# A change to a kernel

A Trainium2 kernel in Tile. Each change is traced through the code before it is run; then its result is given, and at the end why.

## The inputs

From the reference program:

~~~python
kernel_name = 'mk_seq_preln_d1_jaxref_r4_e4cb5b'
~~~

The reference program's inputs, by name, type and shape:

~~~text
L0_attn_x: float32 [8, 1024, 256]
L0_attn_ln1_g: float32 [256]
L0_attn_ln1_b: float32 [256]
L0_attn_ln2_g: float32 [256]
L0_attn_ln2_b: float32 [256]
L0_attn_Wr: float32 [256, 256]
L0_attn_Ww: float32 [256, 256]
L0_attn_Wk: float32 [256, 256]
L0_attn_Wv: float32 [256, 256]
L0_attn_Wo: float32 [256, 256]
L0_attn_time_decay: float32 [256]
L0_attn_time_first: float32 [256]
L0_attn_Wkey: float32 [1024, 256]
L0_attn_Wval: float32 [256, 1024]
L0_attn_Wrec: float32 [256, 256]
L0_ffn_expert_sel: float32 [32, 256]
L0_ffn_keys: float32 [32, 256, 128]
L0_ffn_values: float32 [32, 128, 256]
~~~

## The kernel

This version passes the check below.

~~~python
from contextlib import ExitStack
import concourse.bass as bass
import concourse.tile as tile
from concourse import mybir
from concourse._compat import with_exitstack
from concourse.masks import make_identity
F32 = mybir.dt.float32
AF = mybir.ActivationFunctionType
ALU = mybir.AluOpType
P = 128
EPS = 1e-5
WKV_EPS = 1e-8
TOP = 4
PAD = 4
@with_exitstack
def rwkv_then_gated_experts(
    ctx: ExitStack,
    tc: tile.TileContext,
    x: bass.AP,
    cols: bass.AP,
    w_att: bass.AP,
    w_key: bass.AP,
    w_val: bass.AP,
    w_sel: bass.AP,
    keys: bass.AP,
    values: bass.AP,
    out: bass.AP,
):
    nc = tc.nc
    B, S, D = x.shape
    F = w_key.shape[-1]
    NE = keys.shape[1]
    KC = D // P
    FC = F // P
    TB = 512
    NT = TB // P
    NB = S // TB
    const = ctx.enter_context(tc.tile_pool(name="const", bufs=1))
    p1 = ctx.enter_context(tc.tile_pool(name="p1", bufs=1))
    p2 = ctx.enter_context(tc.tile_pool(name="p2", bufs=2))
    p3 = ctx.enter_context(tc.tile_pool(name="p3", bufs=3))
    PSUM = bass.MemoryType.PSUM
    ps_a = ctx.enter_context(tc.tile_pool(name="ps_a", bufs=3, space=PSUM))
    ps_h = ctx.enter_context(tc.tile_pool(name="ps_h", bufs=2, space=PSUM))
    ps_o = ctx.enter_context(tc.tile_pool(name="ps_o", bufs=3, space=PSUM))
    blocks = [(b, n) for b in range(B) for n in range(NB)]
    def load(i):
        b, n = blocks[i]
        xt = p2.tile([P, NT, D], F32, tag="x", name=f"x_{i}")
        nc.sync.dma_start(out=xt, in_=x[b, n * TB : (n + 1) * TB, :].rearrange("(t p) d -> p t d", p=P))
        return xt
    loaded = {0: load(0)}
    ident = const.tile([P, P], F32, name="ident")
    make_identity(nc, ident)
    nhalf = const.tile([P, NT], F32, name="nhalf")
    nc.gpsimd.memset(nhalf, -0.5)
    csb = const.tile([P, 5, KC], F32, name="csb")
    nc.scalar.dma_start(out=csb, in_=cols)
    att = const.tile([P, 6, KC, D], F32, name="att")
    for m in range(6):
        nc.scalar.dma_start(out=att[:, m], in_=w_att[m].rearrange("(c p) e -> p c e", p=P))
    wkey = const.tile([P, KC, F], F32, name="wkey")
    nc.sync.dma_start(out=wkey, in_=w_key.rearrange("(c p) f -> p c f", p=P))
    wval = const.tile([P, FC, D], F32, name="wval")
    nc.sync.dma_start(out=wval, in_=w_val.rearrange("(c p) d -> p c d", p=P))
    wsel = const.tile([P, KC, NE], F32, name="wsel")
    nc.scalar.dma_start(out=wsel, in_=w_sel.rearrange("(c p) e -> p c e", p=P))
    EG = 4
    ksb, vsb = [], []
    for g in range(NE // EG):
        kt = const.tile([P, EG, KC, P], F32, name=f"ksb_{g}")
        nc.sync.dma_start(out=kt, in_=keys[:, g * EG : (g + 1) * EG])
        vt = const.tile([P, EG, D], F32, name=f"vsb_{g}")
        nc.scalar.dma_start(out=vt, in_=values[:, g * EG : (g + 1) * EG])
        ksb.append(kt)
        vsb.append(vt)
    W_R, W_W, W_K, W_V, W_O, W_REC = range(6)
    ones = const.tile([P, TB], F32, name="ones")
    nc.gpsimd.memset(ones, 1.0)
    edec = const.tile([P, KC], F32, name="edec")
    nc.scalar.activation(edec, csb[:, 4, :], AF.Exp)
    decay = const.tile([P, KC, TB], F32, name="decay")
    for c in range(KC):
        nc.vector.tensor_scalar(decay[:, c, :], ones, edec[:, c : c + 1], None, ALU.mult)
    def norm(src, dst, i, k):
        mv = p2.tile([P, NT, 2], F32, tag="mv", name=f"mv_{i}_{k}")
        for t in range(NT):
            st = p3.tile([P, 6], F32, tag="st", name=f"st_{i}_{k}_{t}")
            nc.vector.bn_stats(st, src[:, t, :])
            nc.vector.bn_aggr(mv[:, t, :], st)
        ve = p2.tile([P, NT], F32, tag="ve", name=f"ve_{i}_{k}")
        nc.gpsimd.tensor_scalar(ve, mv[:, :, 1], EPS, None, ALU.add)
        rs = p2.tile([P, NT], F32, tag="rs", name=f"rs_{i}_{k}")
        nc.gpsimd.tensor_tensor(rs, ve, nhalf, ALU.pow)
        for t in range(NT):
            nc.vector.tensor_scalar(
                dst[:, t, :], src[:, t, :], mv[:, t, 0:1], rs[:, t : t + 1], ALU.subtract, ALU.mult
            )
    def transposed(src, c, i, k):
        ps = ps_a.tile([P, TB], F32, tag="a", name=f"tr_{i}_{k}_{c}")
        for t in range(NT):
            nc.tensor.transpose(ps[:, t * P : (t + 1) * P], src[:, t, c * P : (c + 1) * P], ident)
        return ps
    def project(w, rhs, i, k):
        ps = ps_a.tile([P, TB], F32, tag="a", name=f"pj_{i}_{k}")
        for c in range(KC):
            nc.tensor.matmul(ps, w(c), rhs[:, c, :], start=(c == 0), stop=(c == KC - 1))
        return ps
    state = {}
    ready = {}
    def front(i):
        b, n = blocks[i]
        xt = loaded.pop(i)
        if i + 1 < len(blocks):
            loaded[i + 1] = load(i + 1)
        xa = p1.tile([P, NT, D], F32, tag="xa", name=f"xa_{i}")
        norm(xt, xa, i, "a")
        yield
        xn = p1.tile([P, NT, D], F32, tag="xn", name=f"xn1_{i}")
        norm(xa, xn, i, "b")
        yield
        yield
        xT = p1.tile([P, KC, TB], F32, tag="xT", name=f"xT1_{i}")
        for c in range(KC):
            ps = transposed(xn, c, i, "b")
            nc.scalar.activation(
                xT[:, c, :], ps, AF.Identity, bias=csb[:, 1, c : c + 1], scale=csb[:, 0, c : c + 1]
            )
            yield
        num = p2.tile([P, KC, TB], F32, tag="num", name=f"num_{i}")
        den = p2.tile([P, KC, TB], F32, tag="den", name=f"den_{i}")
        rw = p1.tile([P, KC, TB], F32, tag="rw", name=f"rw_{i}")
        last = state.get("last") if n else None
        for c in range(KC):
            es = slice(c * P, (c + 1) * P)
            ps = project(lambda k: att[:, W_W, k, es], xT, i, f"w{c}")
            ek = p2.tile([P, TB], F32, tag="ek", name=f"ek_{i}_{c}")
            nc.scalar.activation(ek, ps, AF.Exp)
            yield
            ps = project(lambda k: att[:, W_K, k, es], xT, i, f"k{c}")
            nc.vector.tensor_tensor(ek, ps, ek, ALU.subtract)
            nc.scalar.activation(ek, ek, AF.Exp)
            yield
            ps = project(lambda k: att[:, W_V, k, es], xT, i, f"v{c}")
            ev = p2.tile([P, TB], F32, tag="ev", name=f"ev_{i}_{c}")
            nc.vector.tensor_tensor(ev, ps, ek, ALU.mult)
            yield
            ps = project(lambda k: att[:, W_R, k, es], xT, i, f"r{c}")
            er = p2.tile([P, TB], F32, tag="er", name=f"er_{i}_{c}")
            nc.scalar.activation(er, ps, AF.Exp, scale=-1.0)
            num0 = last[0][:, c, TB - 1 : TB] if last else 0.0
            den0 = last[1][:, c, TB - 1 : TB] if last else 0.0
            nc.vector.tensor_tensor_scan(num[:, c, :], decay[:, c, :], ev, num0, ALU.mult, ALU.add)
            nc.vector.tensor_tensor_scan(den[:, c, :], decay[:, c, :], ek, den0, ALU.mult, ALU.add)
            yield
            rc = rw[:, c, :]
            nc.vector.tensor_scalar(rc, den[:, c, :], WKV_EPS, None, ALU.add)
            nc.vector.scalar_tensor_tensor(rc, er, 1.0, rc, ALU.add, ALU.mult)
            nc.vector.reciprocal(rc, rc)
            nc.gpsimd.tensor_tensor(rc, num[:, c, :], rc, ALU.mult)
            yield
        state["last"] = (num, den)
        yield
        yield
        for h in range(NT // 2):
            ps = ps_a.tile([P, 2, D], F32, tag="a", name=f"tm_{i}_{h}")
            for j in range(2):
                t = 2 * h + j
                for c in range(KC):
                    nc.tensor.matmul(
                        ps[:, j, :],
                        rw[:, c, t * P : (t + 1) * P],
                        att[:, W_O, c, :],
                        start=(c == 0),
                        stop=(c == KC - 1),
                    )
            half = xa[:, 2 * h : 2 * h + 2, :]
            nc.vector.tensor_tensor(half, ps, half, ALU.add)
            yield
        xn = p1.tile([P, NT, D], F32, tag="xn", name=f"xn2_{i}")
        norm(xa, xn, i, "c")
        nc.gpsimd.tensor_tensor(xt, xt, xa, ALU.add)
        yield
        yield
        xT = p1.tile([P, KC, TB], F32, tag="xT", name=f"xT2_{i}")
        for c in range(KC):
            ps = transposed(xn, c, i, "c")
            nc.scalar.activation(
                xT[:, c, :], ps, AF.Identity, bias=csb[:, 3, c : c + 1], scale=csb[:, 2, c : c + 1]
            )
            yield
        k2 = p1.tile([P, FC, TB], F32, tag="k2", name=f"k2_{i}")
        for f in range(FC):
            ps = project(lambda k: wkey[:, k, f * P : (f + 1) * P], xT, i, f"f{f}")
            rk = p2.tile([P, TB], F32, tag="rk", name=f"rk_{i}_{f}")
            nc.scalar.activation(rk, ps, AF.Relu)
            nc.gpsimd.tensor_tensor(k2[:, f, :], rk, rk, ALU.mult)
            yield
        acc = p2.tile([P, NT, D], F32, tag="acc", name=f"acc_{i}")
        for h in range(NT // 2):
            ps = ps_a.tile([P, 2, D], F32, tag="a", name=f"rec_{i}_{h}")
            for j in range(2):
                t = 2 * h + j
                for c in range(KC):
                    nc.tensor.matmul(
                        ps[:, j, :],
                        xT[:, c, t * P : (t + 1) * P],
                        att[:, W_REC, c, :],
                        start=(c == 0),
                        stop=(c == KC - 1),
                    )
            sg = p2.tile([P, 2, D], F32, tag="sg", name=f"sg_{i}_{h}")
            nc.scalar.activation(sg, ps, AF.Exp, scale=-1.0)
            nc.vector.tensor_scalar(sg, sg, 1.0, None, ALU.add)
            nc.vector.reciprocal(sg, sg)
            yield
            ps = ps_a.tile([P, 2, D], F32, tag="a", name=f"cm_{i}_{h}")
            for j in range(2):
                t = 2 * h + j
                for f in range(FC):
                    nc.tensor.matmul(
                        ps[:, j, :],
                        k2[:, f, t * P : (t + 1) * P],
                        wval[:, f, :],
                        start=(f == 0),
                        stop=(f == FC - 1),
                    )
            nc.vector.tensor_tensor(sg, ps, sg, ALU.mult)
            nc.gpsimd.tensor_tensor(acc[:, 2 * h : 2 * h + 2, :], sg, xt[:, 2 * h : 2 * h + 2, :], ALU.add)
            yield
        xn = p1.tile([P, NT, D], F32, tag="xn", name=f"xn3_{i}")
        norm(acc, xn, i, "d")
        yield
        yield
        xT = p2.tile([P, KC, TB], F32, tag="xm", name=f"xm_{i}")
        for c in range(KC):
            nc.scalar.copy(xT[:, c, :], transposed(xn, c, i, "d"))
            yield
        ps = ps_a.tile([P, NT, NE], F32, tag="a", name=f"lg_{i}")
        for t in range(NT):
            for c in range(KC):
                nc.tensor.matmul(
                    ps[:, t, :],
                    xT[:, c, t * P : (t + 1) * P],
                    wsel[:, c, :],
                    start=(c == 0),
                    stop=(c == KC - 1),
                )
        el = p2.tile([P, NT, NE], F32, tag="el", name=f"el_{i}")
        nc.scalar.activation(el, ps, AF.Exp, scale=-1.0)
        e2 = p2.tile([P, NT, NE], F32, tag="e2", name=f"e2_{i}")
        nc.vector.tensor_scalar(e2, el, 1.0, None, ALU.add)
        ga = p2.tile([P, NT, NE + PAD], F32, tag="ga", name=f"ga_{i}")
        nc.gpsimd.memset(ga[:, :, NE:], -1.0)
        nc.vector.reciprocal(ga[:, :, :NE], e2)
        m8 = p2.tile([P, NT, 8], F32, tag="m8", name=f"m8_{i}")
        rp = p2.tile([P, NT, NE + PAD], F32, tag="rp", name=f"rp_{i}")
        for t in range(NT):
            nc.vector.max(m8[:, t, :], ga[:, t, :])
        nc.vector.memset(m8[:, :, TOP:], -1.0)
        for t in range(NT):
            nc.vector.match_replace(rp[:, t, :], m8[:, t, :], ga[:, t, :], 0.0)
        gf = p2.tile([P, NT, NE], F32, tag="gf", name=f"gf_{i}")
        nc.vector.tensor_tensor(gf, ga[:, :, :NE], rp[:, :, :NE], ALU.subtract)
        ready[i] = (xT, gf, acc)
        yield
    def expert(i, e):
        xT = ready[i][0]
        kt, s = ksb[e // EG], e % EG
        ph = ps_h.tile([P, TB], F32, tag="h", name=f"ph_{i}_{e}")
        for c in range(KC):
            nc.tensor.matmul(ph, kt[:, s, c, :], xT[:, c, :], start=(c == 0), stop=(c == KC - 1))
        hs = p3.tile([P, TB], F32, tag="hs", name=f"hs_{i}_{e}")
        nc.scalar.activation(hs, ph, AF.Relu)
        return hs
    def expert_out(i, e, hs):
        _, gf, acc = ready[i]
        vt, s = vsb[e // EG], e % EG
        for h in range(NT // 2):
            po = ps_o.tile([P, 2, D], F32, tag="o", name=f"po_{i}_{e}_{h}")
            for j in range(2):
                t = 2 * h + j
                nc.tensor.matmul(po[:, j, :], hs[:, t * P : (t + 1) * P], vt[:, s, :], start=True, stop=True)
            for j in range(2):
                t = 2 * h + j
                nc.vector.scalar_tensor_tensor(
                    acc[:, t, :], po[:, j, :], gf[:, t, e : e + 1], acc[:, t, :], ALU.mult, ALU.add
                )
    for _ in front(0):
        pass
    for i, (b, n) in enumerate(blocks):
        ahead = front(i + 1) if i + 1 < len(blocks) else iter(())
        hs = expert(i, 0)
        for e in range(NE):
            nxt = expert(i, e + 1) if e + 1 < NE else None
            next(ahead, None)
            expert_out(i, e, hs)
            next(ahead, None)
            hs = nxt
        nc.sync.dma_start(
            out=out[b, n * TB : (n + 1) * TB, :].rearrange("(t p) d -> p t d", p=P), in_=ready.pop(i)[2]
        )
        for _ in ahead:
            pass
def kernel(
    L0_attn_x, L0_attn_ln1_g, L0_attn_ln1_b, L0_attn_ln2_g, L0_attn_ln2_b, L0_attn_Wr, L0_attn_Ww,
    L0_attn_Wk, L0_attn_Wv, L0_attn_Wo, L0_attn_time_decay, L0_attn_time_first, L0_attn_Wkey,
    L0_attn_Wval, L0_attn_Wrec, L0_ffn_expert_sel, L0_ffn_keys, L0_ffn_values,
):
    import numpy as np
    import concourse.bacc as bacc
    from concourse.bass_utils import run_bass_kernel_spmd
    a = np.asarray
    x = a(L0_attn_x)
    D = x.shape[-1]
    vectors = (L0_attn_ln1_g, L0_attn_ln1_b, L0_attn_ln2_g, L0_attn_ln2_b, L0_attn_time_decay)
    weights = (L0_attn_Wr, L0_attn_Ww, L0_attn_Wk, L0_attn_Wv, L0_attn_Wo, L0_attn_Wrec)
    keys = a(L0_ffn_keys)
    NE, _, ES = keys.shape
    given = {
        "x": x,
        "cols": np.stack([a(v) for v in vectors]).reshape(len(vectors), D // P, P).transpose(2, 0, 1),
        "w_att": np.stack([a(w).T for w in weights]),
        "w_key": a(L0_attn_Wkey).T,
        "w_val": a(L0_attn_Wval).T,
        "w_sel": a(L0_ffn_expert_sel).T,
        "keys": keys.reshape(NE, D // P, P, ES).transpose(2, 0, 1, 3),
        "values": a(L0_ffn_values).transpose(1, 0, 2),
    }
    nc = bacc.Bacc("TRN2", target_bir_lowering=False, num_devices=1)
    arrays, args = {}, []
    for name, v in given.items():
        v = np.ascontiguousarray(v)
        arrays[f"in_{name}"] = v
        args.append(nc.dram_tensor(f"in_{name}", v.shape, mybir.dt.from_np(v.dtype), kind="ExternalInput").ap())
    args.append(nc.dram_tensor("out_0", x.shape, F32, kind="ExternalOutput").ap())
    with tile.TileContext(nc) as tc:
        rwkv_then_gated_experts(tc, *args)
    r = run_bass_kernel_spmd(nc, [arrays], core_ids=[0])
    return r.results[0]["out_0"]
~~~

## The check

Each version is built for the chip and then run in the instruction-level simulator with its race detector on. The run must end, and the outputs must be finite and agree with the reference within bounds. A version can fail by a data race, a semaphore race, a deadlock, NaN or inf, wrong values, a read of memory that it has not written, or a refusal by the build. The simulator fills memory that was never written with NaN and refuses most reads of bytes that still belong to an earlier tile. Tile gives a tile its slot at its first write; tiles of one tag take their slots in the order in which the code first writes them, while other ready work may be reordered; a deadlock over slots is found when the kernel is built.

## Change 1, to the kernel above

~~~diff
--- before.py
+++ after.py
@@ -5,15 +5,24 @@
 from concourse._compat import with_exitstack
 from concourse.masks import make_identity
 F32 = mybir.dt.float32
+BF16 = mybir.dt.bfloat16
+U32 = mybir.dt.uint32
+I32 = mybir.dt.int32
 AF = mybir.ActivationFunctionType
 ALU = mybir.AluOpType
+AX = mybir.AxisListType
+PSUM = bass.MemoryType.PSUM
+DRAM = bass.MemoryType.DRAM
+ET = mybir.EngineType
 P = 128
 EPS = 1e-5
 WKV_EPS = 1e-8
 TOP = 4
 PAD = 4
+TS = 256
+GROUPS = (12, 4)
 @with_exitstack
-def rwkv_then_gated_experts(
+def rwkv_then_routed_experts(
     ctx: ExitStack,
     tc: tile.TileContext,
     x: bass.AP,
@@ -22,31 +31,38 @@
     w_key: bass.AP,
     w_val: bass.AP,
     w_sel: bass.AP,
-    keys: bass.AP,
-    values: bass.AP,
+    w_exp: bass.AP,
     out: bass.AP,
 ):
     nc = tc.nc
     B, S, D = x.shape
     F = w_key.shape[-1]
-    NE = keys.shape[1]
+    NE = w_exp.shape[1]
     KC = D // P
     FC = F // P
     TB = 512
     NT = TB // P
     NB = S // TB
+    SJ = TS // P
+    EW = KC * P + D
     const = ctx.enter_context(tc.tile_pool(name="const", bufs=1))
+    keep = ctx.enter_context(tc.tile_pool(name="keep", bufs=1))
     p1 = ctx.enter_context(tc.tile_pool(name="p1", bufs=1))
     p2 = ctx.enter_context(tc.tile_pool(name="p2", bufs=2))
     p3 = ctx.enter_context(tc.tile_pool(name="p3", bufs=3))
-    PSUM = bass.MemoryType.PSUM
-    ps_a = ctx.enter_context(tc.tile_pool(name="ps_a", bufs=3, space=PSUM))
-    ps_h = ctx.enter_context(tc.tile_pool(name="ps_h", bufs=2, space=PSUM))
-    ps_o = ctx.enter_context(tc.tile_pool(name="ps_o", bufs=3, space=PSUM))
+    ps_a = ctx.enter_context(tc.tile_pool(name="ps_a", bufs=4, space=PSUM))
+    ps_c = ctx.enter_context(tc.tile_pool(name="ps_c", bufs=4, space=PSUM))
+    dram = ctx.enter_context(tc.tile_pool(name="dram", bufs=1, space=DRAM))
     blocks = [(b, n) for b in range(B) for n in range(NB)]
+    groups, first = [], 0
+    for size in GROUPS:
+        groups.append(list(range(first, first + size)))
+        first += size
+    assert first == len(blocks)
+    group_of = {i: g for g, members in enumerate(groups) for i in members}
     def load(i):
         b, n = blocks[i]
-        xt = p2.tile([P, NT, D], F32, tag="x", name=f"x_{i}")
+        xt = p3.tile([P, NT, D], F32, tag="x", name=f"x_{i}")
         nc.sync.dma_start(out=xt, in_=x[b, n * TB : (n + 1) * TB, :].rearrange("(t p) d -> p t d", p=P))
         return xt
     loaded = {0: load(0)}
@@ -65,37 +81,62 @@
     nc.sync.dma_start(out=wval, in_=w_val.rearrange("(c p) d -> p c d", p=P))
     wsel = const.tile([P, KC, NE], F32, name="wsel")
     nc.scalar.dma_start(out=wsel, in_=w_sel.rearrange("(c p) e -> p c e", p=P))
-    EG = 4
-    ksb, vsb = [], []
-    for g in range(NE // EG):
-        kt = const.tile([P, EG, KC, P], F32, name=f"ksb_{g}")
-        nc.sync.dma_start(out=kt, in_=keys[:, g * EG : (g + 1) * EG])
-        vt = const.tile([P, EG, D], F32, name=f"vsb_{g}")
-        nc.scalar.dma_start(out=vt, in_=values[:, g * EG : (g + 1) * EG])
-        ksb.append(kt)
-        vsb.append(vt)
+    wexp = const.tile([P, NE, EW], F32, name="wexp")
+    for g in range(4):
+        es = slice(g * NE // 4, (g + 1) * NE // 4)
+        nc.scalar.dma_start(out=wexp[:, es], in_=w_exp[:, es])
     W_R, W_W, W_K, W_V, W_O, W_REC = range(6)
-    ones = const.tile([P, TB], F32, name="ones")
-    nc.gpsimd.memset(ones, 1.0)
     edec = const.tile([P, KC], F32, name="edec")
     nc.scalar.activation(edec, csb[:, 4, :], AF.Exp)
-    decay = const.tile([P, KC, TB], F32, name="decay")
-    for c in range(KC):
-        nc.vector.tensor_scalar(decay[:, c, :], ones, edec[:, c : c + 1], None, ALU.mult)
-    def norm(src, dst, i, k):
+    ones = const.tile([P, P], BF16, name="ones")
+    nc.gpsimd.memset(ones, 1.0)
+    before = const.tile([P, P], BF16, name="before")
+    nc.gpsimd.affine_select(
+        before, ones, pattern=[[1, P]], compare_op=ALU.is_gt, fill=0.0, base=0, channel_multiplier=-1
+    )
+    region1, xs, ys, n_tiles, rows = [], [], [], [], []
+    for g, members in enumerate(groups):
+        gt = len(members) * TB
+        r = const.tile([P, NT, NE], F32, name=f"region1_{g}")
+        nc.gpsimd.iota(
+            r, pattern=[[0, NT], [gt, NE]], base=1, channel_multiplier=0, allow_small_or_imprecise_dtypes=True
+        )
+        region1.append(r)
+        n_tiles.append(gt * TOP // TS + NE)
+        rows.append(NE * gt + NE * TS)
+        xs.append(dram.tile([rows[g], D], F32, name=f"xs_{g}"))
+        ys.append(dram.tile([rows[g], D], F32, name=f"ys_{g}"))
+    n_most = max(len(m) for m in groups) * TB // TS
+    thr = const.tile([P, NE, n_most], F32, name="thr")
+    nc.gpsimd.iota(
+        thr, pattern=[[0, NE], [TS, n_most]], base=0, channel_multiplier=0, allow_small_or_imprecise_dtypes=True
+    )
+    tile_no = const.tile([P, 1], F32, name="tile_no")
+    nc.gpsimd.iota(
+        tile_no, pattern=[[0, 1]], base=0, channel_multiplier=1, allow_small_or_imprecise_dtypes=True
+    )
+    acc_d = [dram.tile([TB, D], F32, name=f"acc_{i}") for i in range(len(blocks))]
+    def moments(src, i, k):
         mv = p2.tile([P, NT, 2], F32, tag="mv", name=f"mv_{i}_{k}")
         for t in range(NT):
             st = p3.tile([P, 6], F32, tag="st", name=f"st_{i}_{k}_{t}")
             nc.vector.bn_stats(st, src[:, t, :])
             nc.vector.bn_aggr(mv[:, t, :], st)
+        return mv
+    def rsqrt(var, i, k):
         ve = p2.tile([P, NT], F32, tag="ve", name=f"ve_{i}_{k}")
-        nc.gpsimd.tensor_scalar(ve, mv[:, :, 1], EPS, None, ALU.add)
-        rs = p2.tile([P, NT], F32, tag="rs", name=f"rs_{i}_{k}")
+        nc.gpsimd.tensor_scalar(ve, var, EPS, None, ALU.add)
+        rs = p2.tile([P, NT], F32, tag=f"rs_{k}", name=f"rs_{i}_{k}")
         nc.gpsimd.tensor_tensor(rs, ve, nhalf, ALU.pow)
+        return rs
+    def norm(src, dst, i, k):
+        mv = moments(src, i, k)
+        rs = rsqrt(mv[:, :, 1], i, k)
         for t in range(NT):
             nc.vector.tensor_scalar(
                 dst[:, t, :], src[:, t, :], mv[:, t, 0:1], rs[:, t : t + 1], ALU.subtract, ALU.mult
             )
+        return mv, rs
     def transposed(src, c, i, k):
         ps = ps_a.tile([P, TB], F32, tag="a", name=f"tr_{i}_{k}_{c}")
         for t in range(NT):
@@ -107,29 +148,40 @@
             nc.tensor.matmul(ps, w(c), rhs[:, c, :], start=(c == 0), stop=(c == KC - 1))
         return ps
     state = {}
-    ready = {}
+    counted = {}
+    routed = {}
+    scatters = {g: [] for g in range(len(groups))}
+    stores = {g: [] for g in range(len(groups))}
+    def apart(kind, g, ins):
+        key = f"{kind}_{g}"
+        tc.declare_no_dep(ins.ins, group=key, reason="the rows are disjoint")
+        tc.add_to_no_dep_group(key, ins.ins)
     def front(i):
         b, n = blocks[i]
+        g = group_of[i]
         xt = loaded.pop(i)
         if i + 1 < len(blocks):
             loaded[i + 1] = load(i + 1)
-        xa = p1.tile([P, NT, D], F32, tag="xa", name=f"xa_{i}")
-        norm(xt, xa, i, "a")
+        xa = p2.tile([P, NT, D], F32, tag="xa", name=f"xa_{i}")
+        mv, rs = norm(xt, xa, i, "a")
+        vb = p2.tile([P, NT], F32, tag="vb", name=f"vb_{i}")
+        nc.gpsimd.tensor_tensor(vb, rs, rs, ALU.mult)
+        nc.gpsimd.tensor_tensor(vb, vb, mv[:, :, 1], ALU.mult)
+        rb = rsqrt(vb, i, "b")
         yield
         xn = p1.tile([P, NT, D], F32, tag="xn", name=f"xn1_{i}")
-        norm(xa, xn, i, "b")
-        yield
-        yield
-        xT = p1.tile([P, KC, TB], F32, tag="xT", name=f"xT1_{i}")
+        for t in range(NT):
+            nc.scalar.activation(xn[:, t, :], xa[:, t, :], AF.Copy, scale=rb[:, t : t + 1])
+        yield
+        xT = p2.tile([P, KC, TB], F32, tag="xT", name=f"xT1_{i}")
         for c in range(KC):
             ps = transposed(xn, c, i, "b")
             nc.scalar.activation(
                 xT[:, c, :], ps, AF.Identity, bias=csb[:, 1, c : c + 1], scale=csb[:, 0, c : c + 1]
             )
             yield
-        num = p2.tile([P, KC, TB], F32, tag="num", name=f"num_{i}")
-        den = p2.tile([P, KC, TB], F32, tag="den", name=f"den_{i}")
         rw = p1.tile([P, KC, TB], F32, tag="rw", name=f"rw_{i}")
+        tail = p2.tile([P, 2, KC], F32, tag="tail", name=f"tail_{i}")
         last = state.get("last") if n else None
         for c in range(KC):
             es = slice(c * P, (c + 1) * P)
@@ -148,20 +200,24 @@
             ps = project(lambda k: att[:, W_R, k, es], xT, i, f"r{c}")
             er = p2.tile([P, TB], F32, tag="er", name=f"er_{i}_{c}")
             nc.scalar.activation(er, ps, AF.Exp, scale=-1.0)
-            num0 = last[0][:, c, TB - 1 : TB] if last else 0.0
-            den0 = last[1][:, c, TB - 1 : TB] if last else 0.0
-            nc.vector.tensor_tensor_scan(num[:, c, :], decay[:, c, :], ev, num0, ALU.mult, ALU.add)
-            nc.vector.tensor_tensor_scan(den[:, c, :], decay[:, c, :], ek, den0, ALU.mult, ALU.add)
+            num0 = last[:, 0, c : c + 1] if last is not None else 0.0
+            den0 = last[:, 1, c : c + 1] if last is not None else 0.0
+            decay = edec[:, c : c + 1].to_broadcast([P, TB])
+            num = p2.tile([P, TB], F32, tag="num", name=f"num_{i}_{c}")
+            den = p2.tile([P, TB], F32, tag="den", name=f"den_{i}_{c}")
+            nc.vector.tensor_tensor_scan(num, decay, ev, num0, ALU.mult, ALU.add)
+            nc.vector.tensor_tensor_scan(den, decay, ek, den0, ALU.mult, ALU.add)
+            if n + 1 < NB:
+                nc.gpsimd.tensor_copy(tail[:, 0, c : c + 1], num[:, TB - 1 : TB])
+                nc.gpsimd.tensor_copy(tail[:, 1, c : c + 1], den[:, TB - 1 : TB])
             yield
             rc = rw[:, c, :]
-            nc.vector.tensor_scalar(rc, den[:, c, :], WKV_EPS, None, ALU.add)
+            nc.vector.tensor_scalar(rc, den, WKV_EPS, None, ALU.add)
             nc.vector.scalar_tensor_tensor(rc, er, 1.0, rc, ALU.add, ALU.mult)
             nc.vector.reciprocal(rc, rc)
-            nc.gpsimd.tensor_tensor(rc, num[:, c, :], rc, ALU.mult)
-            yield
-        state["last"] = (num, den)
-        yield
-        yield
+            nc.vector.tensor_tensor(rc, num, rc, ALU.mult)
+            yield
+        state["last"] = tail
         for h in range(NT // 2):
             ps = ps_a.tile([P, 2, D], F32, tag="a", name=f"tm_{i}_{h}")
             for j in range(2):
@@ -181,22 +237,14 @@
         norm(xa, xn, i, "c")
         nc.gpsimd.tensor_tensor(xt, xt, xa, ALU.add)
         yield
-        yield
-        xT = p1.tile([P, KC, TB], F32, tag="xT", name=f"xT2_{i}")
+        xT = p2.tile([P, KC, TB], F32, tag="xT", name=f"xT2_{i}")
         for c in range(KC):
             ps = transposed(xn, c, i, "c")
             nc.scalar.activation(
                 xT[:, c, :], ps, AF.Identity, bias=csb[:, 3, c : c + 1], scale=csb[:, 2, c : c + 1]
             )
             yield
-        k2 = p1.tile([P, FC, TB], F32, tag="k2", name=f"k2_{i}")
-        for f in range(FC):
-            ps = project(lambda k: wkey[:, k, f * P : (f + 1) * P], xT, i, f"f{f}")
-            rk = p2.tile([P, TB], F32, tag="rk", name=f"rk_{i}_{f}")
-            nc.scalar.activation(rk, ps, AF.Relu)
-            nc.gpsimd.tensor_tensor(k2[:, f, :], rk, rk, ALU.mult)
-            yield
-        acc = p2.tile([P, NT, D], F32, tag="acc", name=f"acc_{i}")
+        sgs = []
         for h in range(NT // 2):
             ps = ps_a.tile([P, 2, D], F32, tag="a", name=f"rec_{i}_{h}")
             for j in range(2):
@@ -213,28 +261,42 @@
             nc.scalar.activation(sg, ps, AF.Exp, scale=-1.0)
             nc.vector.tensor_scalar(sg, sg, 1.0, None, ALU.add)
             nc.vector.reciprocal(sg, sg)
-            yield
-            ps = ps_a.tile([P, 2, D], F32, tag="a", name=f"cm_{i}_{h}")
-            for j in range(2):
-                t = 2 * h + j
-                for f in range(FC):
-                    nc.tensor.matmul(
-                        ps[:, j, :],
-                        k2[:, f, t * P : (t + 1) * P],
-                        wval[:, f, :],
-                        start=(f == 0),
-                        stop=(f == FC - 1),
-                    )
-            nc.vector.tensor_tensor(sg, ps, sg, ALU.mult)
-            nc.gpsimd.tensor_tensor(acc[:, 2 * h : 2 * h + 2, :], sg, xt[:, 2 * h : 2 * h + 2, :], ALU.add)
-            yield
-        xn = p1.tile([P, NT, D], F32, tag="xn", name=f"xn3_{i}")
-        norm(acc, xn, i, "d")
-        yield
-        yield
-        xT = p2.tile([P, KC, TB], F32, tag="xm", name=f"xm_{i}")
+            sgs.append(sg)
+            yield
+        cm = [ps_c.tile([P, 2, D], F32, tag="c", name=f"cm_{i}_{h}") for h in range(NT // 2)]
+        def values_of(f, k2):
+            for t in range(NT):
+                nc.tensor.matmul(
+                    cm[t // 2][:, t % 2, :],
+                    k2[:, t * P : (t + 1) * P],
+                    wval[:, f, :],
+                    start=(f == 0 and t % 2 == 0),
+                    stop=(f == FC - 1),
+                    skip_group_check=True,
+                )
+        pending = None
+        for f in range(FC):
+            ps = project(lambda k: wkey[:, k, f * P : (f + 1) * P], xT, i, f"f{f}")
+            k2 = p3.tile([P, TB], F32, tag="k2", name=f"k2_{i}_{f}")
+            nc.scalar.activation(k2, ps, AF.Relu)
+            nc.scalar.activation(k2, k2, AF.Square)
+            if pending is not None:
+                values_of(*pending)
+            pending = (f, k2)
+            yield
+        values_of(*pending)
+        for h in range(NT // 2):
+            half = xt[:, 2 * h : 2 * h + 2, :]
+            nc.vector.tensor_tensor(sgs[h], cm[h], sgs[h], ALU.mult)
+            nc.vector.tensor_tensor(half, sgs[h], half, ALU.add)
+        yield
+        nc.sync.dma_start(out=acc_d[i].rearrange("(t p) d -> p t d", p=P), in_=xt)
+        x3 = p2.tile([P, NT, D], F32, tag="x3", name=f"x3_{i}")
+        norm(xt, x3, i, "d")
+        yield
+        xT = p2.tile([P, KC, TB], F32, tag="xT", name=f"xT3_{i}")
         for c in range(KC):
-            nc.scalar.copy(xT[:, c, :], transposed(xn, c, i, "d"))
+            nc.scalar.copy(xT[:, c, :], transposed(x3, c, i, "d"))
             yield
         ps = ps_a.tile([P, NT, NE], F32, tag="a", name=f"lg_{i}")
         for t in range(NT):
@@ -248,60 +310,218 @@
                 )
         el = p2.tile([P, NT, NE], F32, tag="el", name=f"el_{i}")
         nc.scalar.activation(el, ps, AF.Exp, scale=-1.0)
-        e2 = p2.tile([P, NT, NE], F32, tag="e2", name=f"e2_{i}")
-        nc.vector.tensor_scalar(e2, el, 1.0, None, ALU.add)
+        nc.vector.tensor_scalar(el, el, 1.0, None, ALU.add)
         ga = p2.tile([P, NT, NE + PAD], F32, tag="ga", name=f"ga_{i}")
-        nc.gpsimd.memset(ga[:, :, NE:], -1.0)
-        nc.vector.reciprocal(ga[:, :, :NE], e2)
+        nc.vector.memset(ga[:, :, NE:], -1.0)
+        nc.vector.reciprocal(ga[:, :, :NE], el)
         m8 = p2.tile([P, NT, 8], F32, tag="m8", name=f"m8_{i}")
         rp = p2.tile([P, NT, NE + PAD], F32, tag="rp", name=f"rp_{i}")
         for t in range(NT):
             nc.vector.max(m8[:, t, :], ga[:, t, :])
         nc.vector.memset(m8[:, :, TOP:], -1.0)
         for t in range(NT):
-            nc.vector.match_replace(rp[:, t, :], m8[:, t, :], ga[:, t, :], 0.0)
-        gf = p2.tile([P, NT, NE], F32, tag="gf", name=f"gf_{i}")
-        nc.vector.tensor_tensor(gf, ga[:, :, :NE], rp[:, :, :NE], ALU.subtract)
-        ready[i] = (xT, gf, acc)
-        yield
-    def expert(i, e):
-        xT = ready[i][0]
-        kt, s = ksb[e // EG], e % EG
-        ph = ps_h.tile([P, TB], F32, tag="h", name=f"ph_{i}_{e}")
-        for c in range(KC):
-            nc.tensor.matmul(ph, kt[:, s, c, :], xT[:, c, :], start=(c == 0), stop=(c == KC - 1))
-        hs = p3.tile([P, TB], F32, tag="hs", name=f"hs_{i}_{e}")
-        nc.scalar.activation(hs, ph, AF.Relu)
-        return hs
-    def expert_out(i, e, hs):
-        _, gf, acc = ready[i]
-        vt, s = vsb[e // EG], e % EG
-        for h in range(NT // 2):
-            po = ps_o.tile([P, 2, D], F32, tag="o", name=f"po_{i}_{e}_{h}")
-            for j in range(2):
-                t = 2 * h + j
-                nc.tensor.matmul(po[:, j, :], hs[:, t * P : (t + 1) * P], vt[:, s, :], start=True, stop=True)
-            for j in range(2):
-                t = 2 * h + j
-                nc.vector.scalar_tensor_tensor(
-                    acc[:, t, :], po[:, j, :], gf[:, t, e : e + 1], acc[:, t, :], ALU.mult, ALU.add
+            nc.vector.match_replace(rp[:, t, :], m8[:, t, :], ga[:, t, :], -2.0)
+        chosen = p2.tile([P, NT, NE], BF16, tag="chosen", name=f"chosen_{i}")
+        nc.vector.tensor_tensor(chosen, ga[:, :, :NE], rp[:, :, :NE], ALU.not_equal)
+        yield
+        ps = ps_a.tile([P, NT, NE], F32, tag="a", name=f"rank_{i}")
+        prior = counted.get(g)
+        nc.tensor.matmul(ps, before, chosen, start=True, stop=False, skip_group_check=True)
+        for s in range(1, NT):
+            nc.tensor.matmul(
+                ps[:, s:, :],
+                ones,
+                chosen[:, : NT - s, :],
+                start=False,
+                stop=(s == NT - 1 and prior is None),
+                skip_group_check=True,
+            )
+        total = p2.tile([P, NT, NE], BF16, tag="total", name=f"total_{i}")
+        if prior is not None:
+            nc.tensor.matmul(ps, ones, prior, start=False, stop=True, skip_group_check=True)
+        chosen_sum = p2.tile([P, NE], F32, tag="csum", name=f"csum_{i}")
+        nc.vector.tensor_reduce(chosen_sum, chosen.rearrange("p t e -> p e t"), AX.X, ALU.add)
+        if prior is not None:
+            nc.vector.tensor_tensor(chosen_sum, chosen_sum, prior[:, 0, :], ALU.add)
+        nc.vector.tensor_copy(total, chosen_sum[:, None, :].to_broadcast([P, NT, NE]))
+        counted[g] = total
+        key = p2.tile([P, NT, NE], F32, tag="key", name=f"key_{i}")
+        nc.vector.tensor_tensor(key, ps, region1[g], ALU.add)
+        nc.vector.tensor_tensor(key, key, chosen, ALU.mult)
+        k8 = p2.tile([P, NT, 8], F32, tag="k8", name=f"k8_{i}")
+        for t in range(NT):
+            nc.vector.max(k8[:, t, :], key[:, t, :])
+        row = keep.tile([P, NT, TOP], U32, name=f"row_{i}")
+        nc.vector.tensor_scalar(row, k8[:, :, :TOP], -1.0, None, ALU.add)
+        yield
+        for t in range(NT):
+            for k in range(TOP):
+                s = nc.gpsimd.indirect_dma_start(
+                    out=xs[g],
+                    out_offset=bass.IndirectOffsetOnAxis(ap=row[:, t, k : k + 1], axis=0),
+                    in_=x3[:, t, :],
+                    in_offset=None,
                 )
-    for _ in front(0):
-        pass
-    for i, (b, n) in enumerate(blocks):
-        ahead = front(i + 1) if i + 1 < len(blocks) else iter(())
-        hs = expert(i, 0)
-        for e in range(NE):
-            nxt = expert(i, e + 1) if e + 1 < NE else None
-            next(ahead, None)
-            expert_out(i, e, hs)
-            next(ahead, None)
-            hs = nxt
-        nc.sync.dma_start(
-            out=out[b, n * TB : (n + 1) * TB, :].rearrange("(t p) d -> p t d", p=P), in_=ready.pop(i)[2]
+                apart("scatter", g, s)
+                scatters[g].append(s)
+            yield
+        eq = p2.tile([P, NT, NE], F32, tag="eq", name=f"eq_{i}")
+        gate = keep.tile([P, NT, TOP], F32, name=f"gate_{i}")
+        for k in range(TOP):
+            nc.vector.tensor_tensor(eq, key, k8[:, :, k : k + 1].to_broadcast([P, NT, NE]), ALU.is_equal)
+            nc.vector.tensor_tensor(eq, eq, ga[:, :, :NE], ALU.mult)
+            nc.vector.tensor_reduce(gate[:, :, k], eq, AX.X, ALU.add)
+        routed[i] = (row, gate)
+        yield
+    def tile_table(g):
+        gt = len(groups[g]) * TB
+        T = n_tiles[g]
+        assert T <= P
+        ps = ps_a.tile([P, NE], F32, tag="a", name=f"count_{g}")
+        nc.tensor.matmul(ps, ones, counted[g][:, 0, :], start=True, stop=True)
+        nj = gt // TS
+        big = p1.tile([P, NE, nj], F32, tag="xn", name=f"big_{g}")
+        cnt = p1.tile([P, NE], F32, tag="cnt", name=f"cnt_{g}")
+        nc.vector.tensor_copy(cnt, ps)
+        nc.vector.tensor_tensor(
+            big, cnt[:, :, None].to_broadcast([P, NE, nj]), thr[:, :, :nj], ALU.is_gt
         )
-        for _ in ahead:
-            pass
+        need = p1.tile([P, NE], F32, tag="need", name=f"need_{g}")
+        nc.vector.tensor_reduce(need, big, AX.X, ALU.add)
+        end = p1.tile([P, NE], F32, tag="end", name=f"end_{g}")
+        one = p1.tile([P, NE], F32, tag="one", name=f"one_{g}")
+        nc.vector.memset(one, 1.0)
+        nc.vector.tensor_tensor_scan(end, one, need, 0.0, ALU.mult, ALU.add)
+        past = p1.tile([P, NE], F32, tag="past", name=f"past_{g}")
+        nc.vector.tensor_scalar(past, end, tile_no[:, 0:1], None, ALU.is_le)
+        both = p1.tile([P, 2], F32, tag="both", name=f"both_{g}")
+        nc.vector.tensor_reduce(both[:, 0:1], past, AX.X, ALU.add)
+        nc.vector.tensor_scalar(need, need, -float(TS), float(gt), ALU.mult, ALU.add)
+        nc.vector.tensor_tensor(need, need, past, ALU.mult)
+        nc.vector.tensor_reduce(both[:, 1:2], need, AX.X, ALU.add)
+        nc.vector.tensor_scalar(both[:, 0:1], both[:, 0:1], float(NE - 1), None, ALU.min)
+        at = p1.tile([P, 1], F32, tag="at", name=f"at_{g}")
+        nc.vector.tensor_scalar(at, tile_no, float(TS), None, ALU.mult)
+        nc.vector.tensor_tensor(both[:, 1:2], both[:, 1:2], at, ALU.add)
+        table = keep.tile([P, 2], I32, name=f"table_{g}")
+        nc.vector.tensor_copy(table, both)
+        return table
+    WHY = "made from counts that sum to the group's choices"
+    def experts(g):
+        table = tile_table(g)
+        T = n_tiles[g]
+        top = rows[g] - TS
+        yield
+        def fetch(t):
+            at = nc.values_load(
+                table[t : t + 1, 1:2],
+                engines=[ET.SP],
+                min_val=0,
+                max_val=top,
+                skip_runtime_bounds_check_because=WHY,
+            )
+            xg = p3.tile([P, SJ, D], F32, tag="xg", name=f"xg_{g}_{t}")
+            nc.sync.dma_start(out=xg, in_=xs[g][bass.ds(at, TS), :].rearrange("(p j) d -> p j d", j=SJ))
+            e = nc.values_load(
+                table[t : t + 1, 0:1],
+                engines=[ET.DVE],
+                min_val=0,
+                max_val=NE - 1,
+                skip_runtime_bounds_check_because=WHY,
+            )
+            w = p2.tile([P, EW], F32, tag="er", name=f"w_{g}_{t}")
+            nc.vector.tensor_copy(w, wexp[:, bass.ds(e, 1), :])
+            return xg, w
+        def turn(t, xg):
+            ps = ps_a.tile([P, KC, TS], F32, tag="a", name=f"trx_{g}_{t}")
+            for c in range(KC):
+                for j in range(SJ):
+                    nc.tensor.transpose(
+                        ps[:, c, j * P : (j + 1) * P], xg[:, j, c * P : (c + 1) * P], ident
+                    )
+            xgT = p2.tile([P, KC, TS], F32, tag="ev", name=f"xgT_{g}_{t}")
+            nc.scalar.copy(xgT, ps)
+            return xgT
+        def hidden(t, xgT, w):
+            ps = ps_a.tile([P, TS], F32, tag="a", name=f"ph_{g}_{t}")
+            for c in range(KC):
+                nc.tensor.matmul(
+                    ps, w[:, c * P : (c + 1) * P], xgT[:, c, :], start=(c == 0), stop=(c == KC - 1)
+                )
+            hs = p2.tile([P, TS], F32, tag="hs", name=f"hs_{g}_{t}")
+            nc.scalar.activation(hs, ps, AF.Relu)
+            return hs
+        def result(t, hs, w):
+            ps = ps_c.tile([P, SJ, D], F32, tag="c", name=f"po_{g}_{t}")
+            for j in range(SJ):
+                nc.tensor.matmul(
+                    ps[:, j, :], hs[:, j * P : (j + 1) * P], w[:, KC * P :], start=True, stop=True
+                )
+            yg = p3.tile([P, SJ, D], F32, tag="yg", name=f"yg_{g}_{t}")
+            nc.vector.tensor_copy(yg, ps)
+            at = nc.values_load(
+                table[t : t + 1, 1:2],
+                engines=[ET.SP],
+                min_val=0,
+                max_val=top,
+                skip_runtime_bounds_check_because=WHY,
+            )
+            s = nc.sync.dma_start(
+                out=ys[g][bass.ds(at, TS), :].rearrange("(p j) d -> p j d", j=SJ), in_=yg
+            )
+            apart("store", g, s)
+        fetched, turned, made = {}, {}, {}
+        AHEAD = 2
+        for step in range(T + AHEAD + 1):
+            if step < T:
+                fetched[step] = fetch(step)
+            if 0 <= (t := step - AHEAD + 1) < T:
+                turned[t] = turn(t, fetched[t][0])
+            if 0 <= (t := step - AHEAD) < T:
+                made[t] = hidden(t, turned.pop(t), fetched[t][1])
+            if 0 <= (t := step - AHEAD - 1) < T:
+                result(t, made.pop(t), fetched.pop(t)[1])
+            yield
+    def combine(g):
+        for i in groups[g]:
+            b, n = blocks[i]
+            row, gate = routed[i]
+            for t in range(NT):
+                rs = slice(n * TB + t * P, n * TB + (t + 1) * P)
+                ac = p2.tile([P, D], F32, tag="ac", name=f"ac_{i}_{t}")
+                nc.sync.dma_start(out=ac, in_=acc_d[i][t * P : (t + 1) * P, :])
+                for k in range(TOP):
+                    gk = p2.tile([P, D], F32, tag=f"g{k}", name=f"g_{i}_{t}_{k}")
+                    nc.gpsimd.indirect_dma_start(
+                        out=gk,
+                        out_offset=None,
+                        in_=ys[g],
+                        in_offset=bass.IndirectOffsetOnAxis(ap=row[:, t, k : k + 1], axis=0),
+                    )
+                    nc.vector.scalar_tensor_tensor(
+                        ac, gk, gate[:, t, k : k + 1], ac, ALU.mult, ALU.add
+                    )
+                nc.sync.dma_start(out=out[b, rs, :], in_=ac)
+                yield
+    def run(*streams):
+        live = [[s, w, 0.0] for s, w in streams]
+        while live:
+            for entry in list(live):
+                entry[2] += entry[1]
+                while entry[2] >= 1.0 and entry in live:
+                    entry[2] -= 1.0
+                    try:
+                        next(entry[0])
+                    except StopIteration:
+                        live.remove(entry)
+    def fronts(members):
+        for i in members:
+            yield from front(i)
+    run((fronts(groups[0]), 1))
+    run((experts(0), 1))
+    run((fronts(groups[1]), 1), (combine(0), 0.3))
+    run((experts(1), 1))
+    run((combine(1), 1))
 def kernel(
     L0_attn_x, L0_attn_ln1_g, L0_attn_ln1_b, L0_attn_ln2_g, L0_attn_ln2_b, L0_attn_Wr, L0_attn_Ww,
     L0_attn_Wk, L0_attn_Wv, L0_attn_Wo, L0_attn_time_decay, L0_attn_time_first, L0_attn_Wkey,
@@ -324,8 +544,13 @@
         "w_key": a(L0_attn_Wkey).T,
         "w_val": a(L0_attn_Wval).T,
         "w_sel": a(L0_ffn_expert_sel).T,
-        "keys": keys.reshape(NE, D // P, P, ES).transpose(2, 0, 1, 3),
-        "values": a(L0_ffn_values).transpose(1, 0, 2),
+        "w_exp": np.concatenate(
+            [
+                keys.reshape(NE, D // P, P, ES).transpose(2, 0, 1, 3).reshape(P, NE, -1),
+                a(L0_ffn_values).transpose(1, 0, 2),
+            ],
+            axis=-1,
+        ),
     }
     nc = bacc.Bacc("TRN2", target_bir_lowering=False, num_devices=1)
     arrays, args = {}, []
@@ -335,6 +560,6 @@
         args.append(nc.dram_tensor(f"in_{name}", v.shape, mybir.dt.from_np(v.dtype), kind="ExternalInput").ap())
     args.append(nc.dram_tensor("out_0", x.shape, F32, kind="ExternalOutput").ap())
     with tile.TileContext(nc) as tc:
-        rwkv_then_gated_experts(tc, *args)
+        rwkv_then_routed_experts(tc, *args)
     r = run_bass_kernel_spmd(nc, [arrays], core_ids=[0])
     return r.results[0]["out_0"]
~~~

### Trace

**Step 1. Hunks in order.**
- Header: new dtypes, TS=256, GROUPS=(12,4). `w_exp` replaces `keys` and `values`.
- Pools: `keep` is added. PSUM becomes `ps_a` 4 + `ps_c` 4. A `dram` pool is added, and x moves to `p3`.
- Constants: `wexp`, BF16 `ones` and `before`, `region1`, `thr`, `tile_no`. DRAM tiles `xs`, `ys`, `acc_d`.
- Norm is split. The second norm is folded into `rb`.
- Scan: `decay` becomes a broadcast of `edec`, and `tail` carries the state.
- Channel mix: `cm` accumulates in `ps_c`, and k2 rotates over 3 slots.
- Routing: `chosen`, `rank`, `total`, `key`, `row`, then scatters into `xs[g]`, then gates.
- `tile_table`, `experts`, `combine`, `run`, and the host packing of `w_exp`.

**Step 2. PSUM.** 4 + 4 one-bank slots make 8. `ps_a` tiles of [P,2,D] must fit 2 KiB, so D is at most 256. With D=256, KC=2, [P,KC,TS] is 512 fp32, exactly one bank. `cm` has 2 tiles per block over 4 slots, and `po` reuses the same tag later. The space fits.

**Step 3. Is the single start in `values_of` right?** At f=0, t=0 has start and clears the bank's bits, then writes columns 0..255. t=1 has no start. Its bits are clear, so it overwrites columns 256..511. From f=1 both add. At f=FC-1 both stop. The Trainium skill's PSUM page allows first_mm on only the first matmul of a bank when the columns are disjoint, and PE matmuls run in program order. `start=(f == 0 and t % 2 == 0)` closes it.

**Step 4. Folded norm.** `xa` has mean 0 and variance v·rs². `vb` computes rs·rs·v, and `rsqrt` adds EPS and raises to -0.5. `xn = xa*rb` equals the second norm. `mv` of "a" is read by `vb` before later tiles of that tag take the slot in turn.

**Step 5. Scan state.** `tail` is written for n+1<NB, both c, before `state["last"] = tail`. The next block has n>0 and reads it. At n=0 the initial value is 0.0. For n=NB-1 it is neither written nor read. The `er`, `ek`, `ev` operands are written first. Closed.

**Step 6. Ranks.** `before[k,m]` is kept where m-k>0, so the matmul counts earlier partitions. s=1..3 adds chosen[u] into ps[u+s], which gives the earlier subtiles. `prior` adds the earlier blocks of the group. Per-partition totals are at most 12·4=48, exact in BF16. PSUM sums in fp32. The key is 1 + e·gt + rank. With 32 experts and gt=6144 it stays under 196609, exact. The four largest keys are the four chosen experts, and `row` is key-1. Rows are distinct, so `apart("scatter", ...)` drops only ordering that disjoint rows do not need. How its builder calls treat a reader outside the group is not printed.

**Step 7. Tile table.** For NE=32, group 0 has T = 6144·4/256 + 32 = 128, and group 1 has 32+32=64. Neither is above 128. For tile t in expert e the start is e·gt + 256·(t - end[e-1]). Past the last needed tile it is NE·gt + 256·(t-total). t-total is under NE, so the start stays at or below `top = rows[g] - TS`. The expert index is clamped to NE-1. All addresses are in bounds.

**Step 8. Could slots deadlock in `experts`?** `w` uses tag "er" with 2 slots. w_0 is written at step 0, w_1 at step 1, w_2 at step 2, while w_0 is last read by `result(0)` at step 3. The copy of w_2 must wait for the matmuls of `result(0)`. Those need hs_0, xgT_0, w_0 and a `ps_c` slot, none of which needs w_2. Other ready work may pass the blocked copy, so a middle trip repeats this and the last trips only drain. xg_3 needs only `turn(0)`, issued at step 1. There is a stall but no cycle.

**Step 9. Operands.** GpSimd touches no PSUM: the new `tensor_copy` calls read SBUF scans. VectorE takes one PSUM input in each of `key`, `sg` and `yg`. The copy `w <- wexp[:, bass.ds(e, 1), :]` has a unit middle dim. Both sides hold EW=512 elements, and how the builder compares the shapes is not printed.

**Step 10. Who writes the rows that `fetch` reads?** The only writers of `xs[g]` are the indirect scatters, one row for each (token, choice): 6144·4 = 24576 rows in group 0. No memset or zero DMA touches `xs`. `fetch` reads full runs of 256 rows: `xs[g][bass.ds(at, TS), :]`. An expert with count c gets ceil(c/256) tiles, so rows e·gt+c up to the tile's end were never written. Take c=1500: 6 tiles read 1536 rows, and 36 of them are unwritten. Only if all counts were multiples of 256 would the needed tiles be clean. Even then, the tiles past the total (32 of them in that case) read NE·gt onward, a region no `row` can name. So an unwritten read is certain for any routing data.

**Step 11. Where does it go?** Those rows hold NaN in the simulator. The DMA puts them in `xg`, with partition p holding rows 2p and 2p+1. `nc.tensor.transpose` takes 128 tokens on the partitions. The Trainium skill gives transpose as `in.T @ identity`: as plain products, NaN·0 would spread one pad row into all 128 tokens, real ones included. If the mode moves data unchanged, NaN stays in the pad columns of `xgT`, then in `ph`, perhaps in `hs`, and in pad rows of `ys`. `combine` gathers only named rows, so final outputs could then stay finite. Nothing before `xgT` masks the values, so NaN is produced on the way in either case.

**Step 12. Remaining places.** `combine` reads `acc_d`, written per block, and `ys` at rows inside used tiles. The gates sum `eq` for one matching key. `w_exp` packing gives keys at c·P and values at KC·P, matching `hidden` and `result`.

**Step 13. Weighing.** Arithmetic, banks, bounds and slots hold. The certain event is the expert tiles reading padding rows of `xs` that nothing fills, first in the fetches of group 0. The DMA carries NaN into the PE transpose and the ScalarE copy. Such padding may be tolerated if only gathered rows are judged, which leaves a real chance of passing. The forecast is NaN on the way.

Verdict before the run: it produces NaN or inf (chance of passing: 39 in 100).

### Result

The version produced NaN or inf.

~~~text
NonfiniteError: xs_0_115 has 16128 nan elements, 24.609375%
~~~

## Trying a fix

Step 10 found this fault: 16128 NaN elements at 24.609375% make a 65536-element read of `xs_0`, 256 rows by 256 columns, with 63 rows unscattered. A repair must write every `xs[g]` row before the scatters, including the tiles past the total, because the fetch itself is refused.

~~~diff
--- before.py
+++ after.py
@@ -95,4 +95,6 @@
         before, ones, pattern=[[1, P]], compare_op=ALU.is_gt, fill=0.0, base=0, channel_multiplier=-1
     )
+    zeros = const.tile([P, NT, D], F32, name="zeros")
+    nc.vector.memset(zeros, 0.0)
     region1, xs, ys, n_tiles, rows = [], [], [], [], []
     for g, members in enumerate(groups):
@@ -106,4 +108,7 @@
         rows.append(NE * gt + NE * TS)
         xs.append(dram.tile([rows[g], D], F32, name=f"xs_{g}"))
+        assert rows[g] % TB == 0
+        for r0 in range(0, rows[g], TB):
+            nc.sync.dma_start(out=xs[g][r0 : r0 + TB, :].rearrange("(t p) d -> p t d", p=P), in_=zeros)
         ys.append(dram.tile([rows[g], D], F32, name=f"ys_{g}"))
     n_most = max(len(m) for m in groups) * TB // TS
~~~

The 204800 and 73728 rows divide into 400 and 144 runs of 512, so every row is zero or scattered when fetched. The fills stay outside the scatter group, so their ordering before scatters should remain. The risks are a no-dependency declaration that loses this order for later scatters, 4 KiB more SBUF per partition, and a gather from `ys` that is judged over unwritten rows. These leave a moderate chance. Chance of passing: 66 in 100.

The patched version was refused by the build.

~~~text
ValueError: Not enough space for pool "p3" with 30.09375 kb per partition, max_allocated=0 in MemoryType.SB. There was 28.1875 kb per partition left
  Pool allocated at kernel.py:52
  line 568, in kernel: rwkv_then_routed_experts(tc, *args)
~~~

### A second try, on top of the first

The build never reached the NaN, so the first cause is neither confirmed nor refuted; its patch fell short on space. Pool `p3` asks for 30.09375 kb per partition and 28.1875 kb are left, 1.90625 kb too few. The patch's `zeros = const.tile([P, NT, D], F32, name="zeros")` takes 4*256*4 bytes, 4 kb, for the whole kernel; without it 32.1875 kb would be left, which is enough. A repair can supply the zero source without a lasting allocation. The `rw` tag of `p1` has one slot of KC*TB*4 = 2*512*4 bytes, also 4 kb. Its first user in code order is the first block, after the fills, so `zeros` can borrow it at no extra space. A smaller constant would leave little margin or need more DMAs.

~~~diff
--- before.py
+++ after.py
@@ -95,5 +95,5 @@
         before, ones, pattern=[[1, P]], compare_op=ALU.is_gt, fill=0.0, base=0, channel_multiplier=-1
     )
-    zeros = const.tile([P, NT, D], F32, name="zeros")
+    zeros = p1.tile([P, NT, D], F32, tag="rw", name="zeros")
     nc.vector.memset(zeros, 0.0)
     region1, xs, ys, n_tiles, rows = [], [], [], [], []
~~~

The SBUF total returns to that of change 1, which built and ran. `rw_0` waits for the last fill's read of `zeros`, and no fill depends on `rw_0`, so the shared slot closes no cycle. Every `xs` row is then written before use. The untested risks remain: whether all scatters of a no-dependency group keep their order after the fills, and whether the gathers from `ys` are judged only on the rows named. Chance of passing: 70 in 100.

The patched version passed the check.

The run confirms that zeroing all of `xs` cures the fetch fault, and that `zeros` fits in the borrowed slot; the patched version was not run on a chip. Scatters still keep enough order after the fills to pass. `rw_0` waits for all 544 fills, which also write rows that scatters overwrite. The first try said that a repair must write every `xs[g]` row before the scatters; the check needs this only of the rows in fetched windows that no scatter writes. The `ys` rows outside the windows stay unwritten, while `result` writes the pad rows inside them; `combine` names no unwritten row, so the code shows no other place to mend.

## Why change 1 failed

The deciding rule comes from the check: memory must be written before a DMA reads it, even where no later result uses the values. Before the change no such gap existed, because `expert` read the dense `xT` and each expert covered all tokens of a block, so no window had padding.

On a chip (not run) pad rows would hold old DRAM bytes. `combine` gathers only named rows. The Trainium skill gives the PE transpose as `out = in.T @ identity`.

The trace in hindsight. Step 10 decided it, and its figures hold on recount: 24576 rows, 36 unwritten for c=1500, and 32 idle tiles when all counts are multiples of 256. The result settles the doubt in steps 11 and 13 about tolerated padding: the check objects already at the DRAM side, so the NaN that both steps have the DMA carry into `xg` and the transpose never got there. It also fits D=256, assumed in step 2. Steps 6 and 9 left builder behaviour open: `apart` beside an access outside its group, and the shapes of the `wexp` copy. The patched version passed with fills outside the scatter group and with that copy unchanged. Its first form also shows that the space count in step 2 covered PSUM alone: SBUF had less than 4 kb to spare.

To carry over. When dense processing is replaced by scattered rows read back in fixed-size windows, compare the rows written with the rows each window covers, including partial last windows and idle ones, and find who fills the remainder before the first read. Count the SBUF that the fill's source takes as well.
